# Conditioned cross-attention with modulated layer norms, output projection and residual

A Trainium2 kernel in raw Bass, and a series of changes to it. Each change is traced through the code, then its result is given.

The prologue normalises and modulates `x` and `ctx` in 512-token blocks, projects them, and stores queries, first-group keys (each split into a high and a low part) and first-group values to DRAM. The attention phase then runs one unit per head group and query block: PE writes score items into `ring`, ACT exponentiates them with `shift` as the bias, and PE accumulates the products in `o_ps`. Alongside, PE projects keys and values of the next head group through `l_ps`, which ACT (`split_hi`) and DVE (`split_lo`, `take_v`) read out. H is 512, so `FT`, `HG` and `NG` are 4, as `TPB` is, and the smallest sizes that the assertions admit are `NT` 25, `ITEMS` 51, `NB` 8 and `KB` 7. Each engine has its own instruction stream; semaphores order them, many counting from `START` = 64, and a check of the sums decides whether an exact second run follows.

## The inputs

The reference program's inputs, by name, type and shape:

~~~text
x: float32 [1, 4096, 512]
ctx_1024: float32 [1, 3202, 512]
cond_1024: float32 [1, 512]
L0_xcond_Wq: float32 [512, 512]
L0_xcond_bq: float32 [512]
L0_xcond_Wkv: float32 [512, 1024]
L0_xcond_bkv: float32 [1024]
L0_xcond_Wp: float32 [512, 512]
L0_xcond_bp: float32 [512]
L0_xcond_Wss_q: float32 [512, 1024]
L0_xcond_bss_q: float32 [1024]
L0_xcond_Wss_kv: float32 [512, 1024]
L0_xcond_bss_kv: float32 [1024]
~~~

## The kernel

This version passes the check below. Parts that the changes do not touch are left out, as marked.

~~~python
from contextlib import ExitStack
import concourse.bass as bass
from concourse import mybir
P = 128
F32 = mybir.dt.float32
F32R = mybir.dt.float32r
I32 = mybir.dt.int32
ALU = mybir.AluOpType
ACT = mybir.ActivationFunctionType
AX_X = mybir.AxisListType.X
RMAX = bass.bass_isa.ReduceOp.max
ds = bass.ds
EPS = 1e-5
NH = 16
SHIFT_OK_SUM = 1e25
SHIFT_OK_RECIP = 1e20
def cross_attention(nc, x, ctx, cond, Wq, bq, Wkv, bkv, Wp, bp, Wss_q, bss_q, Wss_kv, bss_kv, out):
    _, LQ, H = x.shape
    LKV = ctx.shape[1]
    DH = H // NH
    FT = H // P
    HG = P // DH
    NG = NH // HG
    QB = 512
    NB = LQ // QB
    TPB = QB // P
    NT = LKV // P
    TAIL = LKV - NT * P
    CT = 5
    NC = NT // CT
    KB = -(-LKV // QB)
    KP = KB * QB
    RING = 3
    PR = 5
    ADDS = NT - 2
    LAST = NG - 1
    ITEMS = 2 * NT + 1
    UNITS = NG * NB
    SCALE = float(DH) ** -0.5
    SEL = P + TAIL
    assert DH == 32 and HG == 4 and TAIL * HG <= 32 and ITEMS % RING == 0 and NT % PR == 0 and NT % CT == 0
    assert LKV - (KB - 1) * QB == P + TAIL and NB % 2 == 0 and KB == NB - 1
    x2, ctx2, out2 = x[0], ctx[0], out[0]
    q_dram = nc.dram_tensor("q_split", [2, H, LQ], F32).ap()
    k_dram = nc.dram_tensor("k_split", [2, H, KP], F32).ap()
    v_dram = nc.dram_tensor("v_full", [KP, H], F32).ap()
    xt_dram = nc.dram_tensor("ctx_t", [H, KP], F32).ap()
    xb_dram = nc.dram_tensor("x_bias", [LQ, H], F32).ap()
    o_dram = nc.dram_tensor("o_sums", [H, LQ], F32).ap()
    l_dram = nc.dram_tensor("l_sums", [NH, LQ], F32).ap()
    r_dram = nc.dram_tensor("l_recip", [NH, LQ], F32).ap()
    START = 64
    def raise_to_start(eng, sems):
        for s in sems:
            eng.sem_inc(s, START)
    outer = ExitStack()
    flag = outer.enter_context(nc.sbuf_tensor("flag", [1, 1], I32))
    flag_ready = outer.enter_context(nc.semaphore("flag_ready"))
    def again(eng):
        eng.wait_ge(flag_ready, 1)
        return eng.If(eng.value_load(flag[0:1, 0:1], min_val=0, max_val=1))
    def prologue():
        with ExitStack() as st:
            def sb(name, shape, dt=F32):
                return st.enter_context(nc.sbuf_tensor(name, shape, dt))
            def sem(name):
                return st.enter_context(nc.semaphore(name))
# ... lines 68 to 95 left out
            minus_half = sb("minus_half", [P, TPB])
            rstd = sb("rstd", [P, TPB])
            bank = st.enter_context(nc.psum_tensor("bank", [P, 8, 512], F32))
            consts = sem("consts")
            cond_in = sem("cond_in")
            wss_in = sem("wss_in")
            weights_in = sem("weights_in")
            silu_step = sem("silu_step")
            ss_done = sem("ss_done")
            ss_rows = sem("ss_rows")
            ss_cols = sem("ss_cols")
            mod_ready = sem("mod_ready")
            x_in = [sem(f"x_in{i}") for i in range(2)]
            hi_ready = sem("hi_ready")
            rstd_ready = sem("rstd_ready")
            xb_ready = sem("xb_ready")
            wait_carrier = sem("wait_carrier")
            sp_carrier = sem("sp_carrier_p")
            stat_step = sem("stat_step")
            h_ready = sem("h_ready")
            t_ready = sem("t_ready")
            xt_ready = sem("xt_ready")
            proj_done = sem("proj_done")
            lo_ready = sem("lo_ready")
            v_ready = sem("v_ready")
            xb_out = sem("xb_out")
            xt_out = [sem(f"xt_out{i}") for i in range(2)]
            split_out = [sem(f"split_out{i}") for i in range(2)]
            v_out = sem("v_out")
            from_start = [stat_step, h_ready, t_ready, xt_ready, proj_done, lo_ready, v_ready, v_out, xb_out]
            from_start += split_out + xt_out
            class Blk:
                def __init__(self, half, off, kv, last=False):
                    self.half, self.off, self.kv, self.last = half, off, kv, last
                    self.n = 2 * half + off
                    self.par = off % 2
                    self.use = half + off // 2
                    self.splits = NB * FT + (self.n - NB) if kv else self.n * FT
                    self.results = NB * FT + 2 * (self.n - NB) if kv else self.n * FT
                    self.m_tiles = 1 if kv else FT
                def token0(self):
                    return (self.n - NB) * QB if self.kv else self.n * QB
            N_ALL = NB + KB
            def ahead(b, d):
                if isinstance(b.half, int):
                    n = b.n + d
                    return Blk(n // 2, n % 2, n >= NB, n == N_ALL - 1) if n < N_ALL else None
                return Blk(b.half, b.off + d, b.kv)
            def blocks(eng):
# ... lines 145 to 154 left out
            with nc.Block() as block:
                @block.sync
                def _(sp):
# ... lines 158 to 168 left out
                    def store_residual(b):
                        sp.wait_ge(xb_ready, b.n + 1)
                        sp.dma_start(xb_dram[ds(b.token0(), QB), :].rearrange("(j p) f -> p j f", p=P),
                                     xb[:, :, :]).then_inc(xb_out, 16)
                    load(Blk(0, 0, False))
                    load(Blk(0, 1, False))
                    store_residual(Blk(0, 0, False))
                    for b in blocks(sp):
                        if ahead(b, 2):
                            load(ahead(b, 2))
                        if ahead(b, 1) and not ahead(b, 1).kv:
                            store_residual(ahead(b, 1))
                        cols = ds(b.token0(), QB)
                        if b.kv:
                            sp.wait_ge(xt_ready, START + FT * (b.n + 1))
                            sp.dma_start(xt_dram[:, cols].rearrange("(t p) q -> p t q", p=P),
                                         xt[b.par][:, :, :]).then_inc(xt_out[b.par], 16)
                        dst = (k_dram if b.kv else q_dram)[:, 0:b.m_tiles * P, :]
                        sp.wait_ge(lo_ready, START + b.splits + b.m_tiles)
                        sp.sem_inc(sp_carrier, 1)
                        for part, tile in ((0, hi), (1, lo)):
                            sp.dma_start(dst[part, :, cols].rearrange("(t p) q -> p t q", p=P),
                                         tile[b.par][:, 0:b.m_tiles, :].bitcast(F32)).then_inc(split_out[b.par], 16)
                        if b.kv:
                            sp.wait_ge(v_ready, START + b.n - NB + 1)
                            sp.dma_start(v_dram[cols, 0:P].rearrange("(j p) f -> p j f", p=P),
                                         vs[:, :, :]).then_inc(v_out, 16)
                    for par in range(2):
                        sp.wait_ge(split_out[par], START + 32 * ((N_ALL + 1 - par) // 2))
                        sp.wait_ge(xt_out[par], START + 16 * ((KB + 1 - par) // 2))
                    sp.wait_ge(v_out, START + 16 * KB)
                    sp.wait_ge(xb_out, START + 16 * NB)
                @block.gpsimd
                def _(pool):
                    raise_to_start(pool, from_start)
                    nc.gpsimd.memset(ident[:, :], 0.0).then_inc(consts, 1)
                    nc.gpsimd.memset(one1[:, :], 1.0).then_inc(consts, 1)
# ... lines 206 to 209 left out
                    def inverse_deviation(b):
                        pool.wait_ge(stat_step, START + 3 * (b.n + 1))
                        nc.gpsimd.tensor_tensor(rstd[:, :], var_eps[:, :], minus_half[:, :],
                                                ALU.pow).then_inc(rstd_ready, 1)
# ... lines 214 to 219 left out
                def _(pe):
# ... lines 221 to 248 left out
                    for b in blocks(pe):
                        if ahead(b, 1):
                            transposes(ahead(b, 1))
                        pe.wait_ge(xt_ready, START + FT * (b.n + 1))
                        if not b.kv:
                            for m in range(FT):
                                pe.wait_ge(lo_ready, START + FT * (b.n - 1) + m + 1)
# ... lines 256 to 273 left out
                def _(act):
# ... lines 275 to 292 left out
                    def modulate(b):
                        first_kv = isinstance(b.n, int) and b.n == NB
                        act.wait_ge(proj_done, START + b.results - (2 if b.kv and not first_kv else FT))
                        if b.kv:
                            act.wait_ge(xt_out[b.par], START + 16 * (b.use - NB // 2))
# ... lines 298 to 317 left out
                def _(dve):
# ... lines 319 to 324 left out
                    def normalise(b):
# ... lines 326 to 331 left out
                        dve.wait_ge(stat_step, START + 3 * b.n + 1)
                        dve.sem_inc(wait_carrier, 1)
                        for j in tiles:
                            i = nc.vector.bn_aggr(aggr[:, j, :], stats[:, j, :])
                        i.then_inc(stat_step, 1)
                        dve.wait_ge(stat_step, START + 3 * b.n + 2)
                        nc.vector.tensor_scalar_add(var_eps[:, :], aggr[:, :, 1], EPS).then_inc(stat_step, 1)
                        if not b.kv:
                            dve.wait_ge(xb_out, START + 16 * b.n)
                            for j in tiles:
# ... lines 342 to 377 left out
    def attention_and_check():
        with ExitStack() as st:
            def sb(name, shape, dt=F32):
                return st.enter_context(nc.sbuf_tensor(name, shape, dt))
            def sem(name):
                return st.enter_context(nc.semaphore(name))
# ... lines 384 to 413 left out
            def quarter(i):
                return work[:, i * W5:(i + 1) * W5].rearrange("p (g q) -> p g q", g=NG)
# ... lines 416 to 421 left out
            ident = work[:, 3 * W5:3 * W5 + P]
            m_part = work[:, 4 * W5:4 * W5 + 3 * HG * TPB].rearrange("p (c k) -> p c k", k=3)
            m_col = work[:, 4 * W5 + H:4 * W5 + H + HG * TPB]
            ring = st.enter_context(nc.psum_tensor("ring", [P, 2 * RING, 512], F32))
            o_ps = st.enter_context(nc.psum_tensor("o_ps", [P, 512], F32))
            l_ps = st.enter_context(nc.psum_tensor("l_ps", [P, 512], F32))
            consts = sem("consts_a")
            fills = sem("fills")
            exact_consts = sem("exact_consts")
            k_in = [sem(f"k_in{c}") for c in range(NC)]
            tail_in = sem("tail_in")
            q_in = [sem(f"q_in{i}") for i in range(2)]
            s_ready = sem("s_ready")
            e_done = sem("e_done")
            sample_ready = sem("sample_ready")
            sample_max = sem("sample_max")
            wait_carrier = sem("wait_carrier_a")
            sp_carrier = sem("sp_carrier")
            shift_ready = sem("shift_ready")
            task_w_in = sem("task_w_in")
            xt_in = sem("xt_in")
            hi_done = sem("hi_done")
            rows_ready = sem("rows_ready")
            m_ready = sem("m_ready")
            m_turned = sem("m_turned")
            m_rows = sem("m_rows")
            wp_in = sem("wp_in")
            l_blk_in = sem("l_blk_in")
            r_blk_done = sem("r_blk_done")
            r_blk_out = sem("r_blk_out")
            or_in = sem("or_in")
            xy_in = [sem(f"xy_in{i}") for i in range(2)]
            y_done = sem("y_done")
            l_step = sem("l_step")
            l_in = sem("l_in")
# ... lines 457 to 463 left out
            l_ready = sem("l_ready")
            l_taken = sem("l_taken")
            group_max = sem("group_max")
            rows_taken = sem("rows_taken")
            o_out = sem("o_out")
            l_out = sem("l_out")
            kv_ready = sem("kv_ready")
            lo_done = sem("lo_done")
            v_done = sem("v_done")
            k_out = sem("k_out")
            v_out = sem("v_out_a")
            on_ready = sem("on_ready")
            y_added = sem("y_added")
            y_out = [sem(f"y_out{i}") for i in range(2)]
            from_start = [pv_done, p_added, o_ready, o_taken, l_ready, l_taken, group_max, rows_taken, o_out, l_out,
                          kv_ready, lo_done, v_done, k_out, v_out, on_ready, y_added] + y_out
            AT_L = PR + 2
            AT_K, AT_V = 10, 17
            AT_Y = (0, 10, 15, 20)
            AT_SAMPLE = 18
            class Unit:
                def __init__(self, G, half, par):
                    self.G, self.par = G, par
                    self.b = 2 * half + par
                    self.u = G * NB + self.b
                    self.use = G * (NB // 2) + half
                    self.starts_group = isinstance(half, int) and half == 0 and par == 0
            def groups(eng):
                yield 0
                with eng.Fori(1, LAST) as g:
                    yield g
            def scores_done(U, n):
                return U.u * ITEMS + n + 1
            def add_of(t):
                return max(t - 1, 1) if t < 2 or t > 3 else 2
            def tail_of(t, h):
                return t[:, h * P:(h + 1) * P]
            def load_q(sp, g, U):
                sp.wait_ge(o_ready, START + U.u - 1)
                for r in range(4):
                    src = q_dram[r % 2, ds(g * P, P), ds(U.b * QB, QB)].rearrange("(h d) q -> d h q", d=DH)
                    sp.dma_start(qs[U.par][r * DH:(r + 1) * DH, :, :].bitcast(F32), src).then_inc(q_in[U.par], 16)
# ... lines 506 to 513 left out
                                 v_dram[keys, ds(g * P, P)].rearrange("(t p) n -> p t n", p=P)).then_inc(k_in[c], 16)
            def load_tail(sp, g, G):
                sp.wait_ge(o_ready, START + G * NB)
                for r in range(4):
                    src = k_dram[r // 2, ds(g * P, P), NT * P:LKV].rearrange("(h d) k -> d h k", d=DH)
                    dst = kt[r * DH:(r + 1) * DH, :].rearrange("p (h c) -> p h c", c=SEL)[:, :, 0:TAIL]
                    sp.dma_start(dst.bitcast(F32), src).then_inc(tail_in, 16)
                for h in range(HG):
                    sp.dma_start(vt[TAIL * h:TAIL * (h + 1), h * DH:(h + 1) * DH],
                                 v_dram[NT * P:LKV, ds(g * P + h * DH, DH)]).then_inc(tail_in, 16)
            def store_o(sp, g, U):
                sp.wait_ge(o_taken, START + U.u + 1)
                sp.dma_start(o_dram[ds(g * P, P), ds(U.b * QB, QB)], o_sb[:, :]).then_inc(o_out, 16)
            def store_l(sp, g, U):
                sp.wait_ge(l_taken, START + U.u + 1)
                sp.dma_start(l_dram[ds(g * HG, HG), ds(U.b * QB, QB)], l_sb[0:P:DH, :]).then_inc(l_out, 16)
            def load_task_weights(sp, g):
                sp.wait_ge(v_done, START + KB * g)
                for w, col in ((wk, 0), (wv, H)):
                    sp.dma_start(w, Wkv[:, ds((g + 1) * P + col, P)].rearrange("(t p) n -> p t n", p=P)
                                 ).then_inc(task_w_in, 16)
                sp.dma_start(bk_c, bkv[ds((g + 1) * P, P)].rearrange("(p a) -> p a", a=1)).then_inc(task_w_in, 16)
                for j in range(TPB):
                    sp.dma_start(bv_b[:, j, :], bkv[ds((g + 1) * P + H, P)].rearrange("(a n) -> a n", a=1)
                                 .broadcast_to([P, P])).then_inc(task_w_in, 16)
            TASK_W = 16 * (3 + TPB)
            class Task:
                def __init__(self, g, b):
                    self.g, self.b = g, b
                    self.t = g * KB + b
            def load_xt(sp, T):
                sp.wait_ge(kv_ready, START + 2 * T.t)
                sp.sem_inc(sp_carrier, 1)
                sp.dma_start(xt, xt_dram[:, ds(T.b * QB, QB)].rearrange("(t p) q -> p t q", p=P)).then_inc(xt_in, 16)
            def store_task(sp, T):
                cols = ds(T.b * QB, QB)
                rows = ds((T.g + 1) * P, P)
                sp.wait_ge(lo_done, START + T.t + 1)
                sp.dma_start(k_dram[0, rows, cols], k_hi).then_inc(k_out, 16)
                sp.dma_start(k_dram[1, rows, cols], k_lo).then_inc(k_out, 16)
                sp.wait_ge(v_done, START + T.t + 1)
                sp.dma_start(v_dram[cols, rows].rearrange("(j p) f -> p j f", p=P), v_st).then_inc(v_out, 16)
            def load_xy(sp, b, half):
                sp.wait_ge(y_out[half], START + 16 * b)
                sp.dma_start(xy[:, 2 * half:2 * half + 2, :],
                             xb_dram[ds(b * QB + 2 * half * P, 2 * P), :].rearrange("(j p) f -> p j f", p=P)
                             ).then_inc(xy_in[half], 16)
            def store_y(sp, b, half):
                sp.wait_ge(y_added, START + TPB * b + 2 * half + 2)
                sp.dma_start(out2[ds(b * QB + 2 * half * P, 2 * P), :].rearrange("(j p) f -> p j f", p=P),
                             xy[:, 2 * half:2 * half + 2, :]).then_inc(y_out[half], 16)
            def prepare_block(sp, b):
                cols = ds(b * QB, QB)
                U = Unit(LAST, 0, 0)
# ... lines 568 to 580 left out
            def transfers(sp):
                load_q(sp, 0, Unit(0, 0, 0))
                load_keys(sp, 0, 0)
                for g in groups(sp):
# ... lines 585 to 587 left out
                    load_xt(sp, Task(g, 0))
                    if not isinstance(g, int):
                        store_o(sp, g - 1, Unit(g - 1, NB // 2 - 1, 1))
                        store_l(sp, g - 1, Unit(g - 1, NB // 2 - 1, 1))
                    store_task(sp, Task(g, 0))
                    def unit(U, prev, nxt):
                        load_q(sp, g, nxt)
                        load_xt(sp, Task(g, U.b))
                        store_o(sp, g, prev)
                        store_l(sp, g, prev)
                        store_task(sp, Task(g, U.b))
                    with sp.Fori(1, NB // 2) as half:
# ... lines 600 to 603 left out
                    store_l(sp, g, Unit(g, NB // 2 - 1, 0))
                    sp.wait_ge(k_out, START + 32 * KB * (g + 1))
                    sp.wait_ge(v_out, START + 16 * KB * (g + 1))
                    load_keys(sp, g + 1, g + 1)
                U = [Unit(LAST, b // 2, b % 2) for b in range(NB)]
# ... lines 609 to 641 left out
            def exact_transfers(sp):
                with sp.Fori(0, NG) as g:
                    G = g + NG
# ... lines 645 to 659 left out
            def load_sums(sp, runs):
                sp.wait_ge(l_out, START + 16 * runs * UNITS)
                sp.wait_ge(o_out, START + 16 * runs * UNITS)
                sp.wait_ge(on_ready, START + NB)
                sp.dma_start(l_all, l_dram.rearrange("h (a q) -> (h a) q", a=P // NH)).then_inc(l_in, 16)
            def store_reciprocals(sp):
                sp.wait_ge(r_ready, 2)
                sp.dma_start(r_dram.rearrange("h (a q) -> (h a) q", a=P // NH), r_all).then_inc(r_out, 16)
                sp.wait_ge(r_out, 16)
            def sample_maxima(pool):
                with pool.Fori(0, NG) as G:
                    pool.wait_ge(sample_max, G + 1)
                    pool.sem_inc(wait_carrier, 1)
                    nc.gpsimd.partition_all_reduce(g_max[:, :], s_max[:, :], P, RMAX).then_inc(group_max, 1)
            def pe_run(pe, first_G, exact):
                def scores(U, n, first):
                    bank = 2 * (n % RING)
                    if n >= RING:
                        pe.wait_ge(e_done, scores_done(U, n - RING))
                    elif not first:
                        pe.wait_ge(e_done, U.u * ITEMS + n - RING + 1)
                        if n == 0 and U.starts_group:
                            pe.wait_ge(k_in[0], 80 * (U.G + 1))
                    if n == 0:
                        pe.wait_ge(q_in[U.par], 64 * (U.use + 1))
                    if n == ITEMS - 1:
                        if U.starts_group and not exact:
                            pe.wait_ge(tail_in, 128 * (U.G + 1))
                        for h in range(HG):
                            mm = nc.tensor.matmul(ring[:, bank, :], tail_of(kt, h), qs[U.par][:, h, :],
                                                  start=(h == 0), stop=(h == HG - 1 and not exact))
                        if exact:
                            for h in range(HG):
                                mm = nc.tensor.matmul(ring[:, bank, :], tail_of(row_tail, h), m_row[0:1, h, :],
                                                      start=False, stop=(h == HG - 1))
                    else:
                        t, pair = divmod(n, 2)
                        if U.starts_group and not exact and pair == 0 and t % CT == 0 and t > 0:
                            pe.wait_ge(k_in[t // CT], 80 * (U.G + 1))
                        for i in range(2):
                            h = 2 * pair + i
                            mm = nc.tensor.matmul(ring[:, bank + i, :], ks[:, h, t * P:(t + 1) * P],
                                                  qs[U.par][:, h, :], start=True, stop=not exact)
                            if exact:
                                mm = nc.tensor.matmul(ring[:, bank + i, :], row1[0:1, :], m_row[0:1, h, :],
                                                      start=False, stop=True)
                    mm.then_inc(s_ready, 1)
                def weigh(U, t):
                    pe.wait_ge(e_done, scores_done(U, 2 * t + 1))
                    if t == 0:
                        pe.wait_ge(o_taken, START + U.u)
# ... lines 711 to 715 left out
                def weigh_tail(U):
                    pe.wait_ge(e_done, scores_done(U, ITEMS - 1))
                    nc.tensor.matmul(o_ps[:, :], vt[:, :], pt_tail[U.par][:, :], start=False, stop=True,
                                     skip_group_check=True).then_inc(o_ready, 1)
# ... lines 720 to 728 left out
                def unit(U, nxt, side):
                    for t in range(NT):
                        for n in (2 * t + RING, 2 * t + RING + 1):
                            if n < ITEMS:
                                scores(U, n, exact)
                            elif nxt is not None:
                                scores(nxt, n - ITEMS, False)
                        weigh(U, t)
                        side(t)
                    if nxt is not None:
                        scores(nxt, RING - 1, False)
                    weigh_tail(U)
                def sample(G):
                    pe.wait_ge(q_in[0], 64 * (Unit(G, 0, 0).use + 1))
                    pe.wait_ge(k_in[0], 80 * (G + 1))
                    pe.wait_ge(l_taken, START + Unit(G, 0, 0).u - 1)
                    for h in range(HG):
                        mm = nc.tensor.matmul(l_ps[:, h * P:(h + 1) * P], ks[:, h, 0:P], qs[0][:, h, 0:P],
                                              start=True, stop=True)
                    mm.then_inc(sample_ready, 1)
                def project(T, t):
                    k = t - AT_K
                    if k == 0:
                        pe.wait_ge(task_w_in, TASK_W * (T.g + 1))
                        pe.wait_ge(xt_in, 16 * (T.t + 1))
                        pe.wait_ge(l_taken, START + T.g * NB + T.b)
                    if 0 <= k < FT:
                        mm = nc.tensor.matmul(l_ps[:, :], wk[:, k, :], xt[:, k, :], start=(k == 0), stop=(k == FT - 1))
                        if k == FT - 1:
                            mm.then_inc(kv_ready, 1)
                    j = t - AT_V
                    if j == 0:
                        pe.wait_ge(lo_done, START + T.t + 1)
                    if 0 <= j < TPB:
# ... lines 763 to 765 left out
                        if j == TPB - 1:
                            mm.then_inc(kv_ready, 1)
                def output_step(b, j, g, bank):
                    if g == 0:
                        if b == 0 and j == 0:
                            pe.wait_ge(wp_in, 16)
                        pe.wait_ge(on_ready, START + b + 1)
# ... lines 773 to 804 left out
                if exact:
                    with pe.Fori(0, NG) as g:
                        with pe.Fori(0, NB // 2) as half:
                            for par in range(2):
                                U = Unit(g + NG, half, par)
                                row_maxima(U, g * NB + U.b)
                                for n in range(RING):
                                    scores(U, n, True)
                                unit(U, None, lambda t: None)
                                denominators(U)
                    return
# ... lines 816 to 818 left out
                for g in groups(pe):
                    def first_side(t):
                        if t == AT_L:
                            if not isinstance(g, int):
                                denominators(Unit(g - 1, NB // 2 - 1, 1))
                        project(Task(g, 0), t)
                    def side_of(U, prev):
                        def side(t):
                            if t == AT_L:
                                pe.wait_ge(v_done, START + Task(g, U.b).t)
                                denominators(prev)
                            project(Task(g, U.b), t)
                        return side
                    def last_side(t):
                        if t == AT_L:
                            pe.wait_ge(v_done, START + KB * (g + 1))
                            denominators(Unit(g, NB // 2 - 1, 0))
                        if t == AT_SAMPLE:
                            sample(g + 1)
                    unit(Unit(g, 0, 0), Unit(g, 0, 1), first_side)
                    with pe.Fori(1, NB // 2) as half:
                        U = [Unit(g, half - 1, 0), Unit(g, half - 1, 1), Unit(g, half, 0), Unit(g, half, 1)]
# ... lines 841 to 843 left out
                U = [Unit(LAST - 1, NB // 2 - 1, 1)] + [Unit(LAST, b // 2, b % 2) for b in range(NB)]
                for b in range(NB):
                    def side(t):
                        if t == AT_L:
                            if b >= 2:
                                pe.wait_ge(y_added, START + TPB * (b - 2) + 1)
                            if b == 0:
                                pe.wait_ge(sample_max, NG)
                            denominators(U[b])
                        for j, at in enumerate(AT_Y):
                            if b >= 2 and at <= t < at + NG:
                                if t == at:
                                    pe.wait_ge(l_taken, START + U[b + 1].u - (1 if j == 0 else 0))
                                    pe.wait_ge(y_added, START + TPB * (b - 2) + j)
                                output_step(b - 2, j, t - at, l_ps[:, :])
                    unit(U[b + 1], U[b + 2] if b + 1 < NB else None, side)
                denominators(U[NB])
                for b in (NB - 2, NB - 1):
# ... lines 862 to 867 left out
            def act_run(act, first_G, exact):
                bias = zero_bias if exact else shift
                def take_o(U):
                    act.wait_ge(o_ready, START + U.u + 1)
                    act.wait_ge(o_out, START + 16 * U.u)
                    nc.scalar.activation(o_sb[:, :], o_ps[:, :], ACT.Copy).then_inc(o_taken, 1)
                def take_l(U):
                    act.wait_ge(l_ready, START + U.u + 1)
                    act.wait_ge(l_out, START + 16 * U.u)
                    nc.scalar.activation(l_sb[:, :], l_ps[:, :], ACT.Copy).then_inc(l_taken, 1)
                def unit(U, side):
                    for t in range(NT):
                        act.wait_ge(pv_done, START + NT * U.u + t - PR + 1)
                        if t < PR:
                            act.wait_ge(p_added, START + ADDS * (U.u - 1) + add_of(t + NT - PR))
                        else:
                            act.wait_ge(p_added, START + ADDS * U.u + add_of(t - PR))
                        for pair in range(2):
                            n = 2 * t + pair
                            act.wait_ge(s_ready, scores_done(U, n))
                            bank = 2 * (n % RING)
                            nc.scalar.activation(pt[t % PR][:, 2 * pair:2 * pair + 2, :], ring[:, bank:bank + 2, :],
                                                 ACT.Exp, scale=SCALE, bias=bias[:, :]).then_inc(e_done, 1)
                        side(t)
                    act.wait_ge(s_ready, scores_done(U, ITEMS - 1))
                    rows = TAIL * HG
                    nc.scalar.activation(pt_tail[U.par][:, :], ring[0:rows, 2 * ((ITEMS - 1) % RING), :],
                                         ACT.Exp, scale=SCALE, bias=bias[0:rows, :]).then_inc(e_done, 1)
                def new_shift(G):
                    if not (isinstance(G, int) and G == 0):
                        act.wait_ge(e_done, G * NB * ITEMS)
                    act.wait_ge(group_max, START + G + 1)
                    nc.scalar.activation(shift[:, :], g_max[:, :], ACT.Copy, scale=-SCALE).then_inc(shift_ready, 1)
                    act.wait_ge(shift_ready, G + 1)
                def split_hi(T):
                    act.wait_ge(kv_ready, START + 2 * T.t + 1)
                    act.wait_ge(k_out, START + 32 * T.t)
                    nc.scalar.activation(k_hi.bitcast(F32R), l_ps[:, :], ACT.Identity, bias=bk_c).then_inc(hi_done, 1)
                if exact:
                    with act.Fori(0, NG) as g:
                        with act.Fori(0, NB // 2) as half:
                            for par in range(2):
                                U = Unit(g + NG, half, par)
                                unit(U, lambda t: None)
                                take_o(U)
                                take_l(U)
                    return
                def side_of(prev, T):
                    def side(t):
                        if prev is not None and t == 0:
                            take_o(prev)
                        if prev is not None and t == AT_L + 2:
                            take_l(prev)
                        if T is not None and t == AT_K + FT:
                            split_hi(T)
                    return side
                new_shift(0)
                for g in groups(act):
                    before = None if isinstance(g, int) else Unit(g - 1, NB // 2 - 1, 1)
                    unit(Unit(g, 0, 0), side_of(before, Task(g, 0)))
                    with act.Fori(1, NB // 2) as half:
                        U = [Unit(g, half - 1, 0), Unit(g, half - 1, 1), Unit(g, half, 0)]
                        unit(U[1], side_of(U[0], Task(g, U[1].b)))
                        unit(U[2], side_of(U[1], Task(g, U[2].b)))
                    unit(Unit(g, NB // 2 - 1, 1), side_of(Unit(g, NB // 2 - 1, 0), None))
                    new_shift(g + 1)
                U = [Unit(LAST - 1, NB // 2 - 1, 1)] + [Unit(LAST, b // 2, b % 2) for b in range(NB)]
                for b in range(NB):
                    unit(U[b + 1], side_of(U[b], None))
                take_o(U[NB])
                take_l(U[NB])
            def dve_run(dve, first_G, exact):
                def unit(U, side):
                    for t in [1] + list(range(3, NT)):
                        k = add_of(t)
                        dve.wait_ge(e_done, scores_done(U, 2 * t + 1))
                        a = acc[U.par][(k - 1) % 2]
                        if k <= 2:
# ... lines 946 to 951 left out
                def take_sample(G):
                    dve.wait_ge(sample_ready, G + 1)
                    dve.wait_ge(group_max, START + G)
                    nc.vector.reduce_max(s_max[:, :], l_ps[:, :], AX_X).then_inc(sample_max, 1)
                def split_lo(T):
                    dve.wait_ge(hi_done, T.t + 1)
                    nc.vector.scalar_tensor_tensor(out=k_lo.bitcast(F32R), in0=l_ps[:, :], scalar=bk_c, in1=k_hi,
                                                   op0=ALU.add, op1=ALU.subtract).then_inc(lo_done, 1)
                def take_v(T):
                    dve.wait_ge(kv_ready, START + 2 * T.t + 2)
                    dve.wait_ge(v_out, START + 16 * T.t)
                    nc.vector.tensor_tensor(v_st, l_ps[:, :].rearrange("p (j n) -> p j n", j=TPB), bv_b,
                                            ALU.add).then_inc(v_done, 1)
                def take_reciprocals(b):
                    dve.wait_ge(l_blk_in, 16 * (b + 1))
                    if b > 0:
                        dve.wait_ge(r_blk_out, 16 * b)
                    nc.vector.reciprocal(r_blk[:, :], l_blk[:, :]).then_inc(r_blk_done, 1)
                def divide(b):
                    dve.wait_ge(or_in, 16 * (1 + HG) * (b + 1))
                    dve.wait_ge(y_done, TPB * b)
                    nc.vector.tensor_tensor(on, o_in, r_b, ALU.mult).then_inc(on_ready, 1)
                def add_y(b, j, bank):
                    dve.wait_ge(y_done, TPB * b + j + 1)
                    dve.wait_ge(xy_in[j // 2], 16 * (b + 1))
                    nc.vector.tensor_tensor(xy[:, j, :], bank, xy[:, j, :], ALU.add).then_inc(y_added, 1)
# ... lines 978 to 984 left out
                    dve.wait_ge(rows_taken, START + 3 * HG * TPB * (v + 1))
                    nc.vector.tensor_reduce(m_col[:, :], m_part[:, :, :], op=ALU.max, axis=AX_X,
                                            negate=True).then_inc(m_ready, 1)
                    dve.wait_ge(m_turned, v + 1)
                    nc.vector.tensor_copy(m_row[0:1, :, :], ring[0:1, 0:HG, :]).then_inc(m_rows, 1)
                if exact:
                    with dve.Fori(0, NG) as g:
                        with dve.Fori(0, NB // 2) as half:
                            for par in range(2):
                                U = Unit(g + NG, half, par)
                                row_maxima(g * NB + U.b)
                                unit(U, lambda t: None)
                    return
                take_sample(0)
                for g in groups(dve):
                    def task_side(T):
                        def side(t):
                            if t == AT_K + FT + 1:
                                split_lo(T)
                            if t == AT_V + TPB:
                                take_v(T)
                        return side
                    unit(Unit(g, 0, 0), task_side(Task(g, 0)))
                    with dve.Fori(1, NB // 2) as half:
                        for U in (Unit(g, half - 1, 1), Unit(g, half, 0)):
                            unit(U, task_side(Task(g, U.b)))
                    unit(Unit(g, NB // 2 - 1, 1), lambda t: take_sample(g + 1) if t == AT_SAMPLE + 1 else None)
                for b in range(NB):
                    def side(t):
                        if b >= 2:
                            for j, at in enumerate(AT_Y):
                                if t == at + NG - 1:
                                    add_y(b - 2, j, l_ps[:, :])
                        if b >= 1:
                            if t == AT_L + 7:
                                take_reciprocals(b - 1)
                            if t == NT - 1:
                                divide(b - 1)
# ... lines 1023 to 1029 left out
            def reciprocals(dve, runs):
                dve.wait_ge(l_in, 16 * runs)
                nc.vector.reciprocal(r_all, l_all).then_inc(r_ready, 1)
            def check_shift(dve):
# ... lines 1034 to 1036 left out
                dve.wait_ge(l_step, 2)
                nc.vector.tensor_scalar(l_ok[:, 0:1], l_top[:, 0:1], SHIFT_OK_SUM, None, ALU.is_lt)
                nc.vector.tensor_scalar(l_ok[:, 1:2], l_top[:, 1:2], SHIFT_OK_RECIP, None,
                                        ALU.is_lt).then_inc(l_step, 1)
                dve.wait_ge(l_step, 3)
                nc.vector.tensor_tensor(l_ok[:, 2:3], l_ok[:, 0:1], l_ok[:, 1:2], ALU.mult).then_inc(l_step, 1)
                dve.wait_ge(flag_sum, 1)
                nc.vector.tensor_scalar(flag[:, :], l_ps[0:1, 0:1], P - 0.5, None, ALU.is_lt).then_inc(flag_ready, 1)
            with nc.Block() as block:
                @block.sync
                def _(sp):
                    sp.wait_ge(consts, 3)
                    transfers(sp)
                    load_sums(sp, 1)
                    with again(sp):
                        exact_transfers(sp)
                        load_sums(sp, 2)
                        store_reciprocals(sp)
# ... lines 1055 to 1090 left out
                def _(act):
                    act.wait_ge(fills, 2)
                    act_run(act, 0, False)
                    with again(act):
                        act_run(act, NG, True)
# ... lines 1096 to 1105 left out
    def exact_epilogue():
        with ExitStack() as st:
            def sb(name, shape, dt=F32):
                return st.enter_context(nc.sbuf_tensor(name, shape, dt))
            def sem(name):
                return st.enter_context(nc.semaphore(name))
# ... lines 1112 to 1117 left out
            bank = st.enter_context(nc.psum_tensor("bank_e", [P, 8, 512], F32))
# ... lines 1119 to 1126 left out
            def blocks(eng):
                with eng.Fori(0, NB // 2) as i:
                    yield i, 0, 2 * i
                    yield i, 1, 2 * i + 1
            with nc.Block() as block:
                @block.gpsimd
                def _(pool):
                    raise_to_start(pool, from_start)
# ... lines 1135 to 1174 left out
                    def divide(i, par, b):
                        dve.wait_ge(in_all[par], 16 * (1 + HG) * (i + 1))
                        dve.wait_ge(y_done, START + TPB * (b - 1))
                        nc.vector.tensor_tensor(on[par][:, :, :], o_in[par][:, :, :], r_b[par][:, :, :],
                                                ALU.mult).then_inc(on_ready, 1)
                    def add_residual(i, par, b):
                        dve.wait_ge(xb_in[par], 16 * (i + 1))
                        dve.wait_ge(y_out[par], START + 16 * i)
                        for j in range(TPB):
                            dve.wait_ge(y_done, START + TPB * b + j + 1)
                            nc.vector.tensor_tensor(y[par][:, j, :], bank[:, TPB * par + j, :], xb[par][:, j, :],
                                                    ALU.add).then_inc(y_ready, 1)
# ... lines 1187 to 1200 left out
_INS = ['x', 'ctx_1024', 'cond_1024', 'L0_xcond_Wq', 'L0_xcond_bq', 'L0_xcond_Wkv', 'L0_xcond_bkv', 'L0_xcond_Wp',
        'L0_xcond_bp', 'L0_xcond_Wss_q', 'L0_xcond_bss_q', 'L0_xcond_Wss_kv', 'L0_xcond_bss_kv']
def kernel(**inputs):
# ... lines 1204 to 1209 left out
    for name in _INS:
        a = _np.ascontiguousarray(inputs[name])
        arrays[f"in_{name}_dram"] = a
        args.append(nc.dram_tensor(f"in_{name}_dram", a.shape, _mybir.dt.from_np(a.dtype), kind="ExternalInput").ap())
    shape = tuple(inputs['x'].shape)
    args.append(nc.dram_tensor("out_dram", shape, _mybir.dt.float32, kind="ExternalOutput").ap())
# ... lines 1216 to 1219 left out
~~~

## The check

Each version is built for the chip and then run in the instruction-level simulator with its race detector on. The run must end, and the outputs must be finite and agree with the reference within bounds. A version can fail by a data race (a PSUM bank conflict among them), a semaphore race, a deadlock, NaN or inf, wrong values, a read of memory that it has not written, or a refusal by the build. The simulator fills memory that was never written with NaN and refuses most reads of bytes that still belong to an earlier tile.

## Change 1, to the kernel above

~~~diff
--- before.py
+++ after.py
@@ -528,6 +528,7 @@
                 sp.wait_ge(l_taken, START + U.u + 1)
                 sp.dma_start(l_dram[ds(g * HG, HG), ds(U.b * QB, QB)], l_sb[0:P:DH, :]).then_inc(l_out, 16)
             def load_task_weights(sp, g):
+                sp.wait_ge(kv_ready, START + 2 * KB * g)
                 sp.wait_ge(v_done, START + KB * g)
                 for w, col in ((wk, 0), (wv, H)):
                     sp.dma_start(w, Wkv[:, ds((g + 1) * P + col, P)].rearrange("(t p) n -> p t n", p=P)
@@ -543,7 +544,6 @@
                     self.t = g * KB + b
             def load_xt(sp, T):
                 sp.wait_ge(kv_ready, START + 2 * T.t)
-                sp.sem_inc(sp_carrier, 1)
                 sp.dma_start(xt, xt_dram[:, ds(T.b * QB, QB)].rearrange("(t p) q -> p t q", p=P)).then_inc(xt_in, 16)
             def store_task(sp, T):
                 cols = ds(T.b * QB, QB)
~~~

The change removes the `sp_carrier` increment between the `kv_ready` wait and the DMA in `load_xt`, and adds a `kv_ready` wait to `load_task_weights`. Two things are to be checked: whether each write of `xt` is ordered after the previous task's last matmul reading it, and whether the loads into `wk`, `wv`, `bk_c` and `bv_b` are ordered after every read by the preceding tasks.

`load_xt` writes `xt` by a DMA that follows `sp.wait_ge(kv_ready, START + 2 * T.t)`. In `project`, PE raises `kv_ready` twice per task, at the key matmul with `k == FT - 1` and at the value matmul with `j == TPB - 1`. Matmuls complete in program order, so 64 + 2t means that every matmul of task t − 1 is over. The Trainium skill's page on DMA states that a semaphore wait is performed by the issuing sequencer before dispatch. The wait alone holds the DMA back; the deleted `sem_inc` came after it and held nothing.

`load_task_weights` for group g follows tasks 0 to 7g − 1. `kv_ready` at 64 + 14g covers every matmul on `wk` and `wv`. `v_done` at 64 + 7g is raised by the last `take_v`, the reader of `bv_b`. That task's value matmuls waited for `lo_done` from `split_lo`, which waited for `hi_done` from `split_hi`, so both reads of `bk_c` are over.

The added wait closes no circle: `take_v` of task 7g − 1 itself waits for `kv_ready` at 64 + 14g before it raises `v_done`.

Verdict: it passes the check.

Result: the version passed the check.

## Change 2, to the kernel above

~~~diff
--- before.py
+++ after.py
@@ -894,8 +894,6 @@
                     nc.scalar.activation(pt_tail[U.par][:, :], ring[0:rows, 2 * ((ITEMS - 1) % RING), :],
                                          ACT.Exp, scale=SCALE, bias=bias[0:rows, :]).then_inc(e_done, 1)
                 def new_shift(G):
-                    if not (isinstance(G, int) and G == 0):
-                        act.wait_ge(e_done, G * NB * ITEMS)
                     act.wait_ge(group_max, START + G + 1)
                     nc.scalar.activation(shift[:, :], g_max[:, :], ACT.Copy, scale=-SCALE).then_inc(shift_ready, 1)
                     act.wait_ge(shift_ready, G + 1)
~~~

The change removes from `new_shift` the wait on `e_done` that preceded, for every group but the first, the rewriting of `shift`. Two things are to be checked: whether every `Exp` of the previous group, the one into `pt_tail` included, reads `shift` before the new value lands, and whether every `Exp` of the next group reads the new value under the `group_max` and `shift_ready` waits.

ACT ends unit 7 of group 0 with the `Exp`s of items 48 and 49 at t = 24 and of item 50 into `pt_tail`; all three take `shift` as bias. `new_shift(1)` follows, and its `Copy` overwrites `shift` behind `group_max` alone. That count descends from `take_sample` at t = 19, which DVE reaches after `e_done` for item 39. The `pv_done` and `p_added` waits at t = 24 concern tile 19.

ACT's furthest-reaching wait is `s_ready` for item 50. PE issued those scores after `pe.wait_ge(e_done, scores_done(U, n - RING))`, which is item 47 and a count of 7 · 51 + 48 = 405. The `Exp`s numbered 406 to 408 have issued, but no wait that ACT makes shows them finished. The Trainium skill's page on ScalarE states that back-to-back ACTIVATEs overlap, so queue order does not supply the missing completion. The write of `shift` is unordered against those reads, item 49's over all 128 partitions among them.

For the next group, the `Copy` raises `shift_ready` and ACT waits for `G + 1`, so later `Exp`s do read the new value. The overwrite of `shift` remains a data race.

Verdict: it fails with a data race.

Result: the version failed with a data race.

~~~text
RaceCondition: Single-core race (core 0)
WRITE(shift) without proper synchronization with prior op READ(shift) which is Activation instruction #543, but this WRITE is only synchronized with Activation instructions through #541.
Prior Instruction I-11723 : ACT Activation wait:S[s_ready]>=407 out=[dt.float32@pt4_set+1024:[[2048, 128], [1, 1024]]] in=[dt.float32@ring_set+1024:[[3072, 128], [1, 1024]], dt.float32@shift_set:[[1, 128], [1, 1]], 0.1767766952966369, 0] func=ActivationFunctionType.Exp  update:S[e_done]++1
Current Instruction I-11727 : ACT Activation wait:S[group_max]>=66 out=[dt.float32@shift_set:[[1, 128], [1, 1]]] in=[dt.float32@g_max_set:[[1, 128], [1, 1]], 0, -0.1767766952966369, 0] func=ActivationFunctionType.Copy  update:S[shift_ready]++1
~~~

## Change 3, to the kernel above

~~~diff
--- before.py
+++ after.py
@@ -478,7 +478,7 @@
             from_start = [pv_done, p_added, o_ready, o_taken, l_ready, l_taken, group_max, rows_taken, o_out, l_out,
                           kv_ready, lo_done, v_done, k_out, v_out, on_ready, y_added] + y_out
             AT_L = PR + 2
-            AT_K, AT_V = 10, 17
+            AT_K, AT_V = 10, 16
             AT_Y = (0, 10, 15, 20)
             AT_SAMPLE = 18
             class Unit:
@@ -894,8 +894,6 @@
                     nc.scalar.activation(pt_tail[U.par][:, :], ring[0:rows, 2 * ((ITEMS - 1) % RING), :],
                                          ACT.Exp, scale=SCALE, bias=bias[0:rows, :]).then_inc(e_done, 1)
                 def new_shift(G):
-                    if not (isinstance(G, int) and G == 0):
-                        act.wait_ge(e_done, G * NB * ITEMS)
                     act.wait_ge(group_max, START + G + 1)
                     nc.scalar.activation(shift[:, :], g_max[:, :], ACT.Copy, scale=-SCALE).then_inc(shift_ready, 1)
                     act.wait_ge(shift_ready, G + 1)
@@ -916,9 +914,9 @@
                     def side(t):
                         if prev is not None and t == 0:
                             take_o(prev)
-                        if prev is not None and t == AT_L + 2:
+                        if prev is not None and t == AT_L + 1:
                             take_l(prev)
-                        if T is not None and t == AT_K + FT:
+                        if T is not None and t == AT_K + FT - 2:
                             split_hi(T)
                     return side
                 new_shift(0)
@@ -999,7 +997,7 @@
                 for g in groups(dve):
                     def task_side(T):
                         def side(t):
-                            if t == AT_K + FT + 1:
+                            if t == AT_K + FT - 1:
                                 split_lo(T)
                             if t == AT_V + TPB:
                                 take_v(T)
~~~

The change lowers `AT_V` to 16, drops the `e_done` wait in `new_shift`, and moves `take_l` one step and `split_hi` and `split_lo` two steps earlier. Two things are to be checked: whether the previous group's `Exp` reads of `shift` precede its rewrite, and whether `project` can raise `kv_ready` for `split_hi` without any `e_done` increment that ACT issues after that wait.

`new_shift(1)` now overwrites `shift` behind `group_max` only. ACT's furthest-reaching earlier wait is `s_ready` for item 50 of unit 7, whose scores PE issued after `e_done` for item 47. The `Exp`s of items 48 to 50 may still be reading `shift`, which is a race. It lies at the end of the eighth unit of group 0, however, and the second place is met in the first.

In unit 0, `split_hi` sits in ACT's `side(12)`, after the 26 `Exp`s of items 0 to 25, and waits for `kv_ready` at 64 + 1 = 65. PE raises that with the key matmul `k == FT - 1`; with `k = t - AT_K` this is `side(13)`. Ahead of it, PE's step t = 13 begins with `scores` for item 2 · 13 + 3 = 29, which waits for `scores_done(U, 26)`, `e_done` at 27.

The 27th increment is the `Exp` of item 26, which ACT issues at t = 13, behind `split_hi`. ACT waits for PE with `kv_ready` at 64, and PE waits for ACT with `e_done` at 26. The lowered `AT_V` acts only from t = 16 on, and `take_l` has no `prev` in this unit. The run deadlocks.

Verdict: it deadlocks.

Result: the version deadlocked.

~~~text
DeadlockException: Deadlock detected!
simulate(): machine quiescent with 9 timeline(s) still parked — deadlock:
  Core 0: ACT waits for PE, PE waits for ACT.
  The program has branches, so an instruction said to be still to come may never run.
  Core 0: ACT is stuck at I-10713 (EventSemaphore, just before kernel.py:903): kv_ready (Sem178) is 64 and must be >= 65. PE I-3042 (Matmult, kernel.py:756) would add 1, but comes 9 instructions after I-3031, where PE is stuck; 11 more instructions would add to it.
  Core 0: PE is stuck at I-3031 (Matmult, kernel.py:701): e_done (Sem142) is 26 and must be >= 27. ACT I-10718 (Activation, kernel.py:889) would add 1, but comes 3 instructions after I-10713, where ACT is stuck; 891 more instructions would add to it.
[cut]
~~~

## Change 4, to the kernel above

~~~diff
--- before.py
+++ after.py
@@ -916,9 +916,9 @@
                     def side(t):
                         if prev is not None and t == 0:
                             take_o(prev)
-                        if prev is not None and t == AT_L + 2:
+                        if prev is not None and t == AT_L + 1:
                             take_l(prev)
-                        if T is not None and t == AT_K + FT:
+                        if T is not None and t == AT_K + FT - 2:
                             split_hi(T)
                     return side
                 new_shift(0)
@@ -999,7 +999,7 @@
                 for g in groups(dve):
                     def task_side(T):
                         def side(t):
-                            if t == AT_K + FT + 1:
+                            if t == AT_K + FT - 1:
                                 split_lo(T)
                             if t == AT_V + TPB:
                                 take_v(T)
~~~

The change moves `take_l` one step earlier and `split_hi` and `split_lo` two steps earlier in the unit. Two things are to be checked: whether the matmul raising the `kv_ready` count that `split_hi` awaits can issue with only the `e_done` increments preceding that wait on ACT, and whether `denominators` can raise `l_ready` for `take_l` at `AT_L + 1` under the same condition.

In unit 0 of group 0, ACT's `side(12)` now calls `split_hi`, which waits for `kv_ready` at 64 + 1 = 65. By then ACT has issued the `Exp`s of items 0 to 25, so `e_done` can reach 26. PE raises `kv_ready` at the key matmul `k == FT - 1`, where `k = t - AT_K` is 3, in `side(13)`. Before that side, PE's step t = 13 issues `scores` for items 29 and 30. Item 29 waits for `scores_done(U, 26)`, a count of 27.

The 27th increment comes from the `Exp` of item 26, which belongs to ACT's t = 13 and stands behind `split_hi`. So ACT waits for a matmul that PE reaches only after count 27, and PE waits for an `Exp` that ACT reaches only after that matmul. `e_done` stays at 26 and `kv_ready` at 64. DVE then stops too, since its step t = 13 needs 28.

For `take_l` at t = 8, PE calls `denominators` in `side(7)`, after score and weigh waits that end at item 15, 16 increments of the unit, while ACT has issued 18. In the printed waits that placement closes no `e_done` circle, and unit 0 has no `prev` anyway. The deadlock is at `split_hi`.

Verdict: it deadlocks.

Result: the version deadlocked.

~~~text
DeadlockException: Deadlock detected!
simulate(): machine quiescent with 9 timeline(s) still parked — deadlock:
  Core 0: ACT waits for PE, PE waits for ACT.
  The program has branches, so an instruction said to be still to come may never run.
  Core 0: ACT is stuck at I-10713 (EventSemaphore, just before kernel.py:905): kv_ready (Sem178) is 64 and must be >= 65. PE I-3042 (Matmult, kernel.py:756) would add 1, but comes 9 instructions after I-3031, where PE is stuck; 11 more instructions would add to it.
  Core 0: PE is stuck at I-3031 (Matmult, kernel.py:701): e_done (Sem142) is 26 and must be >= 27. ACT I-10718 (Activation, kernel.py:889) would add 1, but comes 3 instructions after I-10713, where ACT is stuck; 891 more instructions would add to it.
[cut]
~~~

## Change 5, to the kernel above

~~~diff
--- before.py
+++ after.py
@@ -478,7 +478,7 @@
             from_start = [pv_done, p_added, o_ready, o_taken, l_ready, l_taken, group_max, rows_taken, o_out, l_out,
                           kv_ready, lo_done, v_done, k_out, v_out, on_ready, y_added] + y_out
             AT_L = PR + 2
-            AT_K, AT_V = 10, 17
+            AT_K, AT_V = 10, 16
             AT_Y = (0, 10, 15, 20)
             AT_SAMPLE = 18
             class Unit:
~~~

The change lowers `AT_V` from 17 to 16, so the value projection and `take_v` come one step earlier in the unit. Two things are to be checked: whether `split_hi` and `split_lo` can raise the `lo_done` count awaited at `t == AT_V` without work PE issues after that wait, and whether the value matmuls write `l_ps` only after both have read it.

PE meets the wait on `lo_done` in `side(16)`, where `j = t - AT_V` is 0. By then it has issued the scores of items 35 and 36 and raised `kv_ready` for the keys in `side(13)`. `split_hi` runs in ACT's `side(14)`, after the `Exp`s through item 29, and needs that `kv_ready` and, by `k_out`, the stores of earlier tasks. `split_lo` runs in DVE's `side(15)`, after `e_done` for item 31, and needs `hi_done`. Item 31 was scored at PE's t = 14, and ACT's `pv_done` wait at t = 15 asks only for tiles through 10. All of this PE work precedes `side(16)`, so the wait is met without anything behind it.

`split_hi` reads `l_ps` and raises `hi_done` on completion. `split_lo` waits for `hi_done`, reads `l_ps` itself and raises `lo_done`. The wait `START + T.t + 1` stands before the first value matmul, so both reads are over before `l_ps` is overwritten, whatever step `AT_V` names.

The other end also fits: the last value matmul falls at t = 19, `take_v` awaits its `kv_ready` at t = 20, and PE has reached `side(19)` on `e_done` through item 39. The next unit's `denominators(prev)` waits for `v_done`.

Verdict: it passes the check.

Result: the version passed the check.
